# A change to a kernel

A Trainium2 kernel in raw Bass. Each change is traced through the code before it is run; then its result is given, and at the end why.

## The kernel

This version passes the check below. Parts that the changes do not touch are left out, as marked.

~~~python
import concourse.bass as bass
from concourse import mybir
import numpy as np
from collections import namedtuple
from contextlib import ExitStack, contextmanager
F32 = mybir.dt.float32
I32 = mybir.dt.int32
ALU = mybir.AluOpType
ACT = mybir.ActivationFunctionType
AX = mybir.AxisListType
MAX_OVER_PARTITIONS = bass.bass_isa.ReduceOp.max
P = 128
F = 128
H = 4
C = F // H
HID = 2 * F
ED = 32
R = 8
T = 8
STACK = P // 32
GE = T * P
# ... lines 22 to 27 stand in the diff
EPS = 1e-5
SOFTMAX_EPS = 1e-16
SLOPE = 0.2
SPREAD = 20.0
BIG = 3.0e38
Shapes = namedtuple("Shapes", "N E NT NP NW NG NB NBATCH BN")
Step = namedtuple("Step", "n slot visit group col base")
def shapes_of(n, e):
    nb = 7
    nbatch = n // (P * nb) + 1
    nbatch += 1 - nbatch % 2
    nt = nbatch * nb
    ng = -(-e // (GE * HALF)) * HALF
    return Shapes(n, e, nt, nt * P, nt * P + P, ng, nb, nbatch, nb * P)
def wait(eng, sem, value):
    if isinstance(value, int) and value <= 0:
        return
    eng.wait_ge(sem, value)
def drive(eng, sh, stages, fast):
    if not fast:
        with eng.Fori(0, sh.NG) as g:
            with eng.Fori(0, sh.NT) as k:
                for stage, lags in stages:
                    stage(*[Step(g * sh.NT + k, 0, g * sh.NT + k, g, k, k * P)] * len(lags))
        return
    def at(n, k, visit):
        for stage, lags in stages:
            steps = []
            for lag in lags:
                inside = not isinstance(n, int) or 0 <= n - lag < sh.NG
                steps.append(Step(n - lag, (k - lag) % RING, visit + (k - lag) // RING, n - lag, n - lag, None) if inside else None)
            if any(st is not None for st in steps):
                stage(*steps)
    most = max(max(lags) for _, lags in stages)
    for n in range(sh.NG + most):
        at(n, n % RING, n // RING)
def short(st):
    return st.slot % HALF, st.visit * (RING // HALF) + st.slot // HALF
def uses_before(i, k):
    return (i - k) // 2
def uses_of(sh, k):
    return (sh.NBATCH + 1 - k) // 2
def sweep(eng, sh, stages):
    def at(n, parity):
# ... lines 72 to 75 left out
    for n in range(peeled):
        at(n, n % 2)
    if sh.NBATCH > peeled:
        with eng.Fori(1, (sh.NBATCH - 1) // 2) as j:
            for step in (1, 2):
                at(j * 2 + step, step % 2)
    if max(lag for _, lag in stages) == 1:
        at(sh.NBATCH, sh.NBATCH % 2)
class Net:
    def __init__(self, nc, ctx, sh, ins, out):
        self.nc, self.ctx, self.sh, self.ins, self.out = nc, ctx, sh, ins, out
        self.phases = 0
        def sb(name, shape, dt=F32):
            return ctx.enter_context(nc.sbuf_tensor(name, shape, dt))
# ... lines 90 to 93 left out
        self.src_i = sb("src_i", [P, sh.NG, T], I32)
        self.rel_i = sb("rel_i", [P, sh.NG, T], I32)
# ... lines 96 to 107 left out
        self.base_i = sb("base_i", [1, sh.NG], I32)
        self.fits = sb("fits", [1, 1], I32)
        self.narrow = sb("narrow", [1, 1], I32)
        def dram(name, shape, dt=F32):
            return nc.dram_tensor(name, shape, dt, kind="Internal").ap()
        self.gat_table = dram("gat_table", (sh.NP, TAB))
        self.adc_table = dram("adc_table", (sh.NW, 2 * H))
        self.mlp_table = dram("mlp_table", (sh.NP, HID))
        self.rel_table = dram("rel_table", (sh.NP * R, F))
        self.rel_index = dram("rel_index", (P, sh.NG, T), I32)
@contextmanager
def phase(net, names, rings=()):
# ... lines 120 to 123 left out
    for n in rings:
        sems[n] = [nc.alloc_semaphore(f"{n}{i}{tag}") for i in range(RING)]
# ... lines 126 to 129 left out
        def sb(name, shape, dt=F32):
            return ctx.enter_context(nc.sbuf_tensor(name + tag, shape, dt))
# ... lines 132 to 142 left out
def one_tile(buf, t):
    return buf[:, bass.ds(t, 1), :].rearrange("p t f -> p (t f)")
# ... lines 145 to 175 left out
def normalise_on_act(nc, sh, out, buf, scale, shift, i):
    for t in range(sh.NB):
        tile = i * sh.NB + t
        last = nc.scalar.activation(one_tile(out, tile), one_tile(buf, tile), ACT.Identity,
                                    scale=scale[:, bass.ds(tile, 1)], bias=shift[:, bass.ds(tile, 1)])
    return last
def normalise_on_dve(nc, sh, out, buf, scale, shift, i):
    for t in range(sh.NB):
        tile = i * sh.NB + t
        last = nc.vector.tensor_scalar(one_tile(out, tile), one_tile(buf, tile), scale[:, bass.ds(tile, 1)],
                                       shift[:, bass.ds(tile, 1)], ALU.mult, ALU.add)
    return last
def prepare(net):
    nc, sh, a = net.nc, net.sh, net.ins
    names = ["loaded", "x_in", "combined", "turned", "turned_copied", "folded", "folded_copied",
             "checked", "check_copied", "check_turned", "index_in", "index_done", "index_out",
             "flag_max", "flag_row"]
    with phase(net, names) as s:
# ... lines 194 to 205 left out
        row = s.sb("row", [1, 2, TAB])
        tmp = s.sb("tmp", [P, 3])
        dst_i = s.sb("dst_i", [P, sh.NG, T], I32)
        src_i = net.src_i
        typ_i = s.sb("typ_i", [P, sh.NG, T], I32)
        rel = net.reld
# ... lines 212 to 214 left out
        slow_i = s.sb("slow_i", [P, sh.NT], I32)
# ... lines 216 to 221 left out
        def _(sp):
# ... lines 223 to 244 left out
            with nc.allow_non_contiguous_dma(reason="small weights, once"):
                for to, of in loads:
                    sp.dma_start(to, of).then_inc(s.loaded, 16)
                sp.dma_start(net.x[:, :, :], a["x"].rearrange("(t p) f -> p t f", p=P)).then_inc(s.x_in, 16)
                sp.wait_ge(s.index_done, 1)
                sp.dma_start(net.rel_index, net.rel_i[:, :, :]).then_inc(s.index_out, 16)
# ... lines 251 to 253 left out
        def _(dve):
# ... lines 255 to 268 left out
            nc.vector.memset(row[:, :, :], 0.0)
            dve.drain()
            mixed(row[:, 0, 0:F], [brow3[:, b, :] for b in range(3)])
# ... lines 272 to 285 left out
            nc.vector.tensor_copy(row[:, 0, AS:AS + 2 * H], pf[0:1, 64:64 + 2 * H])
            nc.vector.memset(row[:, :, ONE:ONE + 1], 1.0)
            nc.vector.scalar_tensor_tensor(net.rel_i[:, :, :].rearrange("p g t -> p (g t)"), src_i[:, :, :].rearrange("p g t -> p (g t)"),
                                           float(R), typ_i[:, :, :].rearrange("p g t -> p (g t)"), ALU.mult, ALU.add)
# ... lines 290 to 297 left out
            nc.vector.tensor_tensor(rel[:, :, :], dst_i[:, :, :], tiled(net.fast_base[:, :], sh.NG, T), ALU.subtract)
            dve.drain()
            flat = rel[:, :, :].rearrange("p g t -> p (g t)")
# ... lines 301 to 316 left out
        def _(pe):
# ... lines 318 to 325 left out
            nc.tensor.matmul(pr[:, 0:2 * TAB], net.ones_row[:, :], row[:, :, :].rearrange("p l c -> p (l c)"), start=True, stop=True)
# ... lines 327 to 329 left out
def turn_nodes(net, s, xb, xt, px):
    nc, sh = net.nc, net.sh
    def stage(i, k):
        wait(nc.gpsimd, s.x_turned, i - 1)
        nc.gpsimd.sem_inc(s.pool_passed, 1)
        nc.gpsimd.tensor_copy(xb[:, k, :, :], net.x[:, bass.ds(i * sh.NB, sh.NB), :]).then_inc(s.x_staged, 1)
# ... lines 336 to 346 left out
def gat_tables(net, layer, keep_self):
    nc, sh = net.nc, net.sh
    names = ["pool_passed", "x_staged", "x_turned", "xt_ready", "product", "half_product", "evacuated", "tab_done", "kept", "stored0", "stored1",
             "bound", "bound_all", "adc_done", "adc_stored", "zero_done", "sp_passed"]
    with phase(net, names) as s:
# ... lines 352 to 362 left out
        table = net.gat_table.rearrange("(t p) c -> p t c", p=P)
# ... lines 364 to 366 left out
        def _(act):
            def keep(i, k):
                act.wait_ge(s.tab_done, i + 1)
                nc.scalar.copy(net.h_self[:, bass.ds(i * sh.NB, sh.NB), :], tab[:, k, :, 0:F]).then_inc(s.kept, 1)
            sweep(act, sh, [(copy, 0)] + ([(keep, 1)] if keep_self else []))
        @s.block.tensor
        def _(pe):
            def multiply(i, k):
                pe.wait_ge(s.xt_ready, i + 1)
                for q, half in enumerate(halves(sh)):
# ... lines 377 to 383 left out
        def _(dve):
            nc.vector.memset(zeros[:, :], 0.0)
            dve.drain().then_inc(s.zero_done, 1)
            def evacuate(i, k):
# ... lines 388 to 390 left out
                for q, half in enumerate(halves(sh)):
# ... lines 392 to 394 left out
                nc.vector.tensor_copy(net.att[:, bass.ds(i * sh.NB, sh.NB), :], tab[:, k, :, AS:TAB])
# ... lines 396 to 420 left out
        def _(sp):
            def store(i, k):
                sp.wait_ge(s.tab_done, i + 1)
                sp.sem_inc(s.sp_passed, 1)
                sp.dma_start(table[:, bass.ds(i * sh.NB, sh.NB), :], tab[:, k, :, :]).then_inc(stored[k], 16)
            sp.wait_ge(s.zero_done, 1)
            sp.dma_start(net.adc_table[sh.NP:sh.NW, :], zeros[:, :]).then_inc(s.adc_stored, 16)
            sweep(sp, sh, [(store, 0)])
            sp.wait_ge(s.adc_done, 1)
            sp.dma_start(net.adc_table[0:sh.NP, :].rearrange("(t p) c -> p t c", p=P), net.adc[:, :, :]).then_inc(s.adc_stored, 16)
# ... lines 431 to 433 left out
def segment_max(net, keep_self):
    nc, sh, a = net.nc, net.sh, net.ins
    names = ["started", "loaded", "gathered", "spread_over", "head_done", "c_done", "c_stored", "sp_passed",
             "pool_passed", "dve_passed"]
    with phase(net, names) as s:
        idx = s.sb("idx", [P, T], I32)
        drow = s.sb("drow", [P, GE], I32)
        rows = s.sb("rows", [P, T, TAB])
# ... lines 442 to 448 left out
        def where_wide(eng, body):
            narrow = eng.value_load(net.narrow[0:1, 0:1], min_val=0, max_val=1)
            with eng.If(narrow == 0):
                body()
        @s.block.sync
        def _(sp):
            def body():
                with sp.Fori(0, sh.NG) as g:
                    wait(sp, s.head_done, g * H)
                    sp.sem_inc(s.sp_passed, 1)
                    sp.dma_start(idx[:, :], a["src_cols"][bass.ds(g, 1), :, :].rearrange("g p t -> p (g t)")).then_inc(s.loaded, 16)
                    sp.dma_start(drow[:, :], a["dst_rows"][bass.ds(g, 1), :].rearrange("g e -> (g e)").partition_broadcast(P)).then_inc(s.loaded, 16)
                sp.wait_ge(s.c_done, 1)
                sp.dma_start(net.adc_table[0:sh.NP, :].rearrange("(t p) c -> p t c", p=P), net.adc[:, :, :]).then_inc(s.c_stored, 16)
# ... lines 463 to 465 left out
        def _(pool):
            def body():
                with pool.Fori(0, sh.NG) as g:
                    pool.wait_ge(s.loaded, (g + 1) * 32)
                    pool.sem_inc(s.pool_passed, 1)
                    for t in range(T):
                        pool.indirect_dma_start(
                            out=rows[:, t, :], out_offset=None, in_=net.gat_table[:, :],
                            in_offset=bass.IndirectOffsetOnAxis(ap=idx[:, t:t + 1], axis=0),
                        ).then_inc(s.gathered, 16)
            where_wide(pool, body)
        @s.block.tensor
        def _(pe):
            def body():
                with pe.Fori(0, sh.NG) as g:
                    pe.wait_ge(s.gathered, (g + 1) * 16 * T)
                    for h in range(H):
                        wait(pe, s.head_done, g * H + h)
                        for t in range(T):
                            last = nc.tensor.matmul(p_as[:, t * P:(t + 1) * P], rows[:, t, AS + h:AS + h + 1].broadcast_to([P, P]),
# ... lines 486 to 489 left out
        def _(dve):
            def body():
                nc.vector.memset(most[:, :, :], -BIG)
                dve.drain()
                with dve.Fori(0, sh.NG) as g:
                    dve.wait_ge(s.loaded, (g + 1) * 32)
                    for h in range(H):
                        dve.wait_ge(s.spread_over, g * H + h + 1)
                        dve.sem_inc(s.dve_passed, 1)
                        with dve.Fori(0, sh.NT) as k:
                            nc.vector.tensor_tensor(iota_base[:, :], net.iota_col[:, :], net.slow_base[:, bass.ds(k, 1)], ALU.add)
                            dve.drain()
                            nc.vector.tensor_scalar(away[:, :], drow[:, :], iota_base[:, 0:1], -BIG, ALU.not_equal, ALU.mult)
                            dve.drain()
                            nc.vector.tensor_tensor(cand[:, :], away[:, :], p_as[:, :], ALU.add)
                            dve.drain()
                            nc.vector.tensor_reduce(best[:, :], cand[:, :], AX.X, ALU.max)
                            dve.drain()
                            nc.vector.tensor_tensor(most[:, bass.ds(k, 1), h], most[:, bass.ds(k, 1), h], best[:, :], ALU.max)
                            dve.drain()
                        dve.drain().then_inc(s.head_done, 1)
                if keep_self:
                    nc.vector.tensor_tensor(most[:, :, :], most[:, :, :], net.att[:, :, 0:H], ALU.max)
                    dve.drain()
                nc.vector.tensor_scalar(most[:, :, :], most[:, :, :], -BIG / 4, None, ALU.max)
                dve.drain()
                nc.vector.tensor_tensor(work[:, :, :], most[:, :, :], net.adc[:, :, 0:H], ALU.add)
                dve.drain()
                nc.vector.scalar_tensor_tensor(net.adc[:, :, H:2 * H], work[:, :, :], SLOPE, work[:, :, :], ALU.mult, ALU.max)
                dve.drain().then_inc(s.c_done, 1)
            where_wide(dve, body)
def pick(eng, net, program):
    if net.only is not None:
        program(net.only)
        return
    fits = eng.value_load(net.fits[0:1, 0:1], min_val=0, max_val=1)
    with eng.If(fits == 1):
        program(True)
    with eng.Else():
        program(False)
def window(eng, net, st, fast):
    if not fast:
        return st.base
    return eng.value_load(net.base_i[0:1, bass.ds(st.group, 1)], min_val=0, max_val=net.sh.NP - 1)
def base_column(net, st, fast):
    table = net.fast_base if fast else net.slow_base
    return table[:, bass.ds(st.col, 1)]
def edge_pass(net, kind):
    nc, sh, a = net.nc, net.sh, net.ins
# ... lines 539 to 545 stand in the diff
        idx = s.sb("idx", [P, T], I32)
        dsts = s.sb("dsts", [P, T], I32)
        rows = s.sb("rows", [P, RING, T, width])
        reld = s.sb("reld", [P, T])
        hot = s.sb("hot", [P, HALF, T, P])
        if gat:
            drow = s.sb("drow", [P, HALF, GE], I32)
            adw = s.sb("adw", [P, HALF, 2 * H])
            hot_t = s.sb("hot_t", [P, 2, GE])
            z = s.sb("z", [P, 2, T * H])
            z2 = s.sb("z2", [P, 2, T * H])
            sums = s.sb("sums", [P, 2, SUMS])
            p_adc = [s.ps(f"p_adc{k}", [P, T, 64]) for k in range(2)]
            p_sum = [s.ps(f"p_sum{k}", [P, 512]) for k in range(2)]
            p_turn = [s.ps(f"p_turn{k}", [P, 512]) for k in range(2)]
            p_keep = s.ps("p_keep", [P, 512])
            p_weight = s.ps("p_weight", [P, 2, T, H])
            p_base = p_keep[:, 2 * P:2 * P + 2]
        if mlp:
            eat = s.sb("eat", [P, HALF, T // STACK, P])
            w1e = s.sb("w1e", [P, STACK, HID])
            w1em = s.sb("w1em", [P, 1])
            gamma = s.sb("gamma", [P, HID])
            beta = s.sb("beta", [P, HID])
            junk = s.sb("junk", [P, T, HID])
            stats = s.sb("stats", [P, RING, 2, T])
            eps = s.sb("eps", [P, 1])
            minus_iota = s.sb("minus_iota", [P, P])
            p_pre = [s.ps(f"p_pre{k}", [P, T // 2, HID]) for k in range(2)]
# ... lines 575 to 581 stand in the diff
        table = net.gat_table if gat else net.mlp_table if mlp else net.rel_table
        indices = net.rel_index if rel else a["src_cols"].rearrange("g p t -> p g t")
        by_dve = T - HOT_ON_ACT if mlp else T
        def depth(fast, k):
            return k if fast else 1
        @s.block.sync
        def _(sp):
            def load(st, fast):
                half, _ = short(st)
                if gat:
                    wait(sp, s.turned_onehot, st.n - depth(fast, HALF) + 1)
                    wait(sp, s.adc_gathered, st.n - depth(fast, HALF) + 1)
                if mlp:
                    wait(sp, s.edge_product, 2 * (st.n - depth(fast, HALF) + 1))
                if not fast:
                    wait(sp, s.onehot, st.n)
                    wait(sp, s.summed, st.n)
                    wait(sp, s.gathered[0], st.n * 16 * T)
                    sp.sem_inc(s.sp_passed, 1)
                    sp.dma_start(idx[:, :], indices[:, bass.ds(st.group, 1), :].rearrange("p g t -> p (g t)")).then_inc(s.index_in, 16)
                    sp.dma_start(dsts[:, :], a["dst_cols"][bass.ds(st.group, 1), :, :].rearrange("g p t -> p (g t)")).then_inc(s.operands_in[half], 16)
                if gat:
# ... lines 604 to 609 stand in the diff
                sp.wait_ge(s.w1e_zero, 1)
                for j in range(STACK):
# ... lines 612 to 618 stand in the diff
            half, visit = short(st)
            wait(eng, s.operands_in[half], (visit + 1) * operands(fast))
        @s.block.gpsimd
        def _(pool):
            def gather(st, fast):
                if not fast:
                    pool.wait_ge(s.index_in, (st.n + 1) * 16)
# ... lines 626 to 632 stand in the diff
                    ).then_inc(s.gathered[st.slot], 16)
            pick(pool, net, lambda fast: drive(pool, sh, [(lambda st: gather(st, fast), [0])], fast))
        @s.block.vector
        def _(dve):
            def one_hot(st, fast):
                k, half = st.slot % 2, st.slot % HALF
                wait_operands(dve, st, fast)
                wait(dve, s.summed, st.n - depth(fast, HALF) + 1)
                if fast:
                    away = net.reld[:, st.group, 0:by_dve]
                else:
                    nc.vector.tensor_scalar(reld[:, :], dsts[:, :], base_column(net, st, fast), None, ALU.subtract)
                    dve.drain()
                    away = reld[:, 0:by_dve]
                nc.vector.tensor_tensor(hot[:, half, 0:by_dve, :], tiled(away, by_dve, P), over_tiles(p_iota[:, :], by_dve, P), ALU.is_equal).then_inc(s.onehot, 1)
                if gat:
                    wait(dve, s.adc_gathered, st.n - depth(fast, 2) + 1)
                    nc.vector.tensor_tensor(p_base[:, k:k + 1], net.iota_col[:, :], base_column(net, st, fast), ALU.add)
                    dve.drain()
                    nc.vector.tensor_tensor(hot_t[:, k, :], drow[:, half, :], p_base[:, k:k + 1].broadcast_to([P, GE]), ALU.is_equal).then_inc(s.turned_onehot, 1)
# ... lines 653 to 659 stand in the diff
                nc.vector.tensor_tensor(zk, rows[:, st.slot, :, AS:AS + H], p_adc[k][:, :, 0:H], ALU.add)
                dve.drain()
                nc.vector.scalar_tensor_tensor(z2[:, k, :], z[:, k, :], SLOPE, z[:, k, :], ALU.mult, ALU.max)
                dve.drain()
                nc.vector.tensor_tensor(zk, z2k, p_adc[k][:, :, H:2 * H], ALU.subtract)
                dve.drain()
                nc.vector.tensor_scalar(z[:, k, :], z[:, k, :], 0.0, None, ALU.min).then_inc(s.logits, 1)
            def weigh(st, fast):
                dve.wait_ge(s.weights_ready, st.n + 1)
                hr = rows[:, st.slot, :, 0:F].rearrange("p t (h c) -> p t h c", c=C)
# ... lines 670 to 676 stand in the diff
                    nc.vector.tensor_tensor(rows[:, st.slot, tt, :], rows[:, st.slot, tt, :], p_pre[half][:, :, :], ALU.add).then_inc(s.pre, 1)
            def scale(st, fast):
                dve.wait_ge(s.deviation, st.n + 1)
                nc.vector.reciprocal(stats[:, st.slot, 1, :], stats[:, st.slot, 0, :])
                dve.drain()
                for t in range(T):
                    nc.vector.scalar_tensor_tensor(rows[:, st.slot, t, :], rows[:, st.slot, t, :], stats[:, st.slot, 1, t:t + 1], p_affine[:, 0, :], ALU.mult, ALU.mult)
                dve.drain()
                nc.vector.tensor_tensor(rows[:, st.slot, :, :], rows[:, st.slot, :, :], over_tiles(p_affine[:, 1, :], T, HID), ALU.add).then_inc(s.scaled, 1)
            def add(st, fast):
                k = st.slot % 2
                first = window(dve, net, st, fast)
                if gat:
                    dve.wait_ge(s.sums_turned, st.n + 1)
                    part, dpart = net.acc[:, 0, bass.ds(first, P)], net.den[:, bass.ds(first, P)]
                    nc.vector.tensor_tensor(part, part, p_turn[k][:, 0:P], ALU.add)
                    nc.vector.tensor_tensor(dpart, dpart, p_turn[k][0:1 + H, P:2 * P], ALU.add)
                elif mlp:
                    dve.wait_ge(s.summed, st.n + 1)
                    part = net.acc[:, :, bass.ds(first, P)]
                    nc.vector.tensor_tensor(part, part, p_sum[k][:, :, :], ALU.add)
                else:
                    dve.wait_ge(s.summed, st.n + 1)
                    part = net.acc[:, 0, bass.ds(first, P)]
                    nc.vector.tensor_tensor(part, part, p_sum[k][:, 0:P], ALU.add)
                dve.drain().then_inc(s.added, 1)
            if mlp:
                nc.vector.memset(eps[:, :], EPS)
                nc.vector.tensor_scalar(minus_iota[:, :], net.iota_row[:, :], -1.0, None, ALU.mult)
                nc.vector.memset(w1e[:, :, :], 0.0)
                dve.drain().then_inc(s.w1e_zero, 1)
                dve.wait_ge(s.weights_in, 16 * (STACK + 2))
                nc.vector.tensor_copy(p_affine[:, 0, :], gamma[:, :])
                nc.vector.tensor_copy(p_affine[:, 1, :], beta[:, :])
                for j in range(STACK):
                    block = w1e[j * ED:(j + 1) * ED, j, :]
                    mean = w1em[j * ED:(j + 1) * ED, :]
                    nc.vector.tensor_reduce(mean, block, AX.X, ALU.add)
                    dve.drain()
                    nc.vector.tensor_scalar(mean, mean, -1.0 / HID, None, ALU.mult)
# ... lines 717 to 721 left out
            def program(fast):
                def of(stage):
                    return lambda *steps: stage(*steps, fast)
                if gat:
                    stages = [(of(logits), [1]), (of(one_hot), [0]), (of(weigh), [1]), (of(add), [2])]
                    if not fast:
                        stages = [(of(one_hot), [0]), (of(logits), [0]), (of(weigh), [0]), (of(add), [0])]
                elif mlp:
                    stages = [(of(one_hot), [0]), (of(pre), [0]), (of(add), [3]), (of(scale), [1])]
                    if not fast:
                        stages = [(of(one_hot), [0]), (of(pre), [0]), (of(scale), [0]), (of(add), [0])]
                else:
                    stages = [(of(one_hot), [0]), (of(add), [1])]
                drive(dve, sh, stages, fast)
            pick(dve, net, program)
        @s.block.scalar
        def _(act):
            def weights(st, fast):
                k = st.slot % 2
                act.wait_ge(s.logits, st.n + 1)
                wait(act, s.messages, st.n - depth(fast, 2) + 1)
                zk = z[:, k, :].rearrange("p (t h) -> p t h", h=H)
                nc.scalar.activation(rows[:, st.slot, :, AS:AS + H], zk, ACT.Exp)
                nc.scalar.activation(p_weight[:, k, :, :], zk, ACT.Exp).then_inc(s.weights_ready, 1)
            def copy_sums(st, fast):
                k = st.slot % 2
                act.wait_ge(s.summed, st.n + 1)
                wait(act, s.sums_turned, st.n - depth(fast, 2) + 1)
                nc.scalar.copy(sums[:, k, :], p_sum[k][:, 0:SUMS]).then_inc(s.sums_copied, 1)
            def square(st, fast):
                k = st.slot % 2
                wait(act, s.scaled, st.n - depth(fast, RING) + 1)
                for t in range(T):
                    if t % (T // 2) == 0:
                        act.wait_ge(s.pre, 2 * st.n + t // (T // 2) + 1)
                    nc.scalar.activation(junk[:, t, :], rows[:, st.slot, t, :], ACT.Square, accum_out=stats[:, st.slot, 0, t:t + 1])
                act.drain()
                nc.scalar.activation(stats[:, st.slot, 0, :], stats[:, st.slot, 0, :], ACT.Sqrt, scale=1.0 / HID, bias=eps[:, 0:1]).then_inc(s.deviation, 1)
            def one_hot(st, fast):
                act.wait_ge(s.onehot, st.n + 1)
                half = st.slot % HALF
                for t in range(by_dve, T):
                    nc.scalar.activation(hot[:, half, t, :], minus_iota[:, :], ACT.Abs, bias=net.reld[:, st.group, t:t + 1] if fast else reld[:, t:t + 1])
                act.drain()
                rest = hot[:, half, by_dve:T, :]
                nc.scalar.activation(rest, rest, ACT.Relu, scale=-1.0, bias=1.0).then_inc(s.onehot_rest, 1)
            def gelu(st, fast):
# ... lines 769 to 784 stand in the diff
                k, half = st.slot % 2, st.slot % HALF
                pe.wait_ge(s.turned_onehot, st.n + 1)
                wait_operands(pe, st, fast)
                wait(pe, s.logits, st.n - depth(fast, 2) + 1)
                for t in range(T):
                    last = nc.tensor.matmul(p_adc[k][:, t, 0:2 * H], hot_t[:, k, t * P:(t + 1) * P], adw[:, half, :], start=True, stop=True)
                last.then_inc(s.adc_gathered, 1)
            def edges(st, fast):
                ring = st.slot % HALF
                wait_operands(pe, st, fast)
                for half in range(2):
                    wait(pe, s.pre, 2 * st.n - 1 + half if fast else 2 * st.n)
                    for j in range(T // 2):
                        last = nc.tensor.matmul(p_pre[half][:, j, :], eat[:, ring, half, :], w1e[:, j, :], start=True, stop=True)
                    last.then_inc(s.edge_product, 1)
            def add_up(st, fast):
                k, half = st.slot % 2, st.slot % HALF
                if gat:
                    pe.wait_ge(s.messages, st.n + 1)
                    wait(pe, s.sums_copied, st.n - depth(fast, 2) + 1)
                    for t in range(T):
                        last = nc.tensor.matmul(p_sum[k][:, 0:SUMS], hot[:, half, t, :], rows[:, st.slot, t, 0:SUMS], start=(t == 0), stop=(t == T - 1))
                elif mlp:
                    pe.wait_ge(s.hidden, st.n + 1)
                    pe.wait_ge(s.onehot_rest, st.n + 1)
                    wait(pe, s.added, st.n - depth(fast, 2) + 1)
                    for b in range(2):
                        for t in range(T):
# ... lines 813 to 819 stand in the diff
                last.then_inc(s.summed, 1)
            def turn(st, fast):
                k = st.slot % 2
                pe.wait_ge(s.sums_copied, st.n + 1)
                wait(pe, s.added, st.n - depth(fast, 2) + 1)
                nc.tensor.transpose(p_turn[k][:, 0:P], sums[:, k, 0:F], net.ident[:, :])
                nc.tensor.transpose(p_turn[k][0:1 + H, P:2 * P], sums[:, k, ONE:SUMS], net.ident[:, :]).then_inc(s.sums_turned, 1)
            def program(fast):
                def of(stage):
                    return lambda *steps: stage(*steps, fast)
                if gat:
                    stages = [(of(turn), [2]), (of(spread_adc), [0]), (of(add_up), [1])]
                    if not fast:
                        stages = [(of(spread_adc), [0]), (of(add_up), [0]), (of(turn), [0])]
                elif mlp:
                    stages = [(of(edges), [0]), (of(add_up), [2 if fast else 0])]
                else:
                    stages = [(of(add_up), [0])]
                drive(pe, sh, stages, fast)
            pe.wait_ge(s.always, 1)
            pick(pe, net, program)
def gat_finish(net, last):
    nc, sh, a = net.nc, net.sh, net.ins
    names = ["vec_in", "staged", "turned", "used", "self_logits", "self_weights", "self_done", "variance", "rooted",
             "inner_normed", "factors", "act_normed", "dve_normed", "stored", "sp_passed"]
    with phase(net, names) as s:
        accb = s.sb("accb", [P, 2, sh.NB, P])
        denb = s.sb("denb", [1 + H, 2, sh.NB, P])
        six = s.sb("six", [P, sh.NT, 6])
        work = s.sb("work", [P, 4, sh.NT])
        scale = s.sb("scale", [P, sh.NT])
        shift = s.sb("shift", [P, sh.NT])
        rd = s.sb("rd", [P, sh.NB, H])
        share = s.sb("share", [P, sh.NB, H])
        if last:
            vec = s.sb("vec", [P, 3, F])
            e = s.sb("e", [P, sh.NT, H])
            loop_logit = s.sb("loop_logit", [P, sh.NT, H])
        o = s.sb("o", [P, sh.NT, F])
        pa = [s.ps(f"pa{k}", [P, 8, P]) for k in range(2)]
# ... lines 860 to 864 left out
        def _(sp):
            if not last:
                return
            for k, name in enumerate(("bias", "gamma", "beta")):
                sp.dma_start(vec[:, k, :], a[f"L3_gnn_{name}"].partition_broadcast(P)).then_inc(s.vec_in, 16)
            def store(i):
                sp.dma_start(out[:, bass.ds(i * nb, nb), :], net.x[:, bass.ds(i * nb, nb), :]).then_inc(s.stored, 16)
            with sp.Fori(0, on_act) as i:
                sp.wait_ge(s.act_normed, i + 1)
                sp.sem_inc(s.sp_passed, 1)
                store(i)
            if on_act < sh.NBATCH:
                sp.wait_ge(s.dve_normed, 1)
                sp.sem_inc(s.sp_passed, 1)
# ... lines 879 to 882 left out
        def _(pool):
# ... lines 884 to 886 left out
            with pool.Fori(0, sh.NBATCH) as i:
                own = net.h_self[:, bass.ds(i * nb, nb), :].rearrange("p t (h c) -> p t h c", c=C)
                nc.gpsimd.tensor_tensor(own, own, e[:, bass.ds(i * nb, nb), :].unsqueeze(3).broadcast_to([P, nb, H, C]), ALU.mult).then_inc(s.self_done, 1)
        @s.block.scalar
        def _(act):
# ... lines 892 to 894 left out
            def stage(i, k):
                wait(act, s.turned, i - 1)
                nc.scalar.copy(accb[:, k, :, :], net.acc[:, 0, bass.ds(i * sh.BN, sh.BN)].rearrange("p (t n) -> p t n", n=P))
                nc.scalar.copy(denb[:, k, :, :], net.den[:, bass.ds(i * sh.BN, sh.BN)].rearrange("p (t n) -> p t n", n=P))
# ... lines 899 to 920 left out
        def _(dve):
# ... lines 922 to 934 left out
            def divide(i, k):
                tiles = bass.ds(i * nb, nb)
# ... lines 937 to 962 left out
            if last:
                norm_factors(nc, s, 1, scale[:, :], shift[:, :], six, work)
                with dve.Fori(0, sh.NBATCH) as i:
                    tiles = bass.ds(i * nb, nb)
# ... lines 967 to 980 left out
def mlp_tables(net):
    nc, sh, a = net.nc, net.sh, net.ins
    names = ["w_in", "w_done", "pool_passed", "x_staged", "x_turned", "xt_ready", "product", "half_product", "evacuated",
             "stored0", "stored1", "sp_passed"]
    with phase(net, names) as s:
# ... lines 986 to 993 left out
        table = net.mlp_table.rearrange("(t p) c -> p t c", p=P)
# ... lines 995 to 1005 left out
        def _(pe):
            def multiply(i, k):
                pe.wait_ge(s.xt_ready, i + 1)
                for q, half in enumerate(halves(sh)):
# ... lines 1010 to 1017 left out
        def _(dve):
            def evacuate(i, k):
                wait(dve, stored[k], uses_before(i, k) * 16)
                for q, half in enumerate(halves(sh)):
# ... lines 1022 to 1034 left out
        def _(sp):
            def store(i, k):
                sp.wait_ge(s.evacuated, 2 * i + 2)
                sp.sem_inc(s.sp_passed, 1)
                sp.dma_start(table[:, bass.ds(i * sh.NB, sh.NB), :], tab[:, k, :, :]).then_inc(stored[k], 16)
# ... lines 1040 to 1044 left out
def mlp_finish(net):
    nc, sh, a = net.nc, net.sh, net.ins
    names = ["w_in", "w2_turned", "w2_copied", "w2u", "w2u_ready", "pool_passed", "x_staged", "x_turned", "sums_staged", "xt_ready", "product", "read",
             "variance", "rooted", "normed", "scaled", "activated", "factors", "act_passed"]
    with phase(net, names) as s:
# ... lines 1050 to 1069 left out
        def _(sp):
            for to, of in [(w2[:, :, :], a["L1_gnn_W2"].rearrange("(k p) o -> p k o", p=P)),
# ... lines 1072 to 1076 left out
                sp.dma_start(to, of).then_inc(s.w_in, 16)
# ... lines 1078 to 1081 left out
        def _(act):
            def stage_sums(i, k):
                wait(act, s.product, i - 1)
                for b in range(2):
                    nc.scalar.copy(sums[:, k, b, :, :], net.acc[:, b, bass.ds(i * sh.BN, sh.BN)].rearrange("p (t n) -> p t n", n=P))
# ... lines 1087 to 1090 left out
            def gelu(i, k):
                act.wait_ge(s.scaled, i + 1)
                act.sem_inc(s.act_passed, 1)
                nc.scalar.activation(o[:, bass.ds(i * nb, nb), :], o[:, bass.ds(i * nb, nb), :], ACT.Gelu).then_inc(s.activated, 1)
# ... lines 1095 to 1122 left out
        def _(dve):
            def join(i, k):
                tiles = bass.ds(i * nb, nb)
# ... lines 1126 to 1128 left out
                for t in range(nb):
                    tile = one_tile(o, i * nb + t)
                    nc.vector.scalar_tensor_tensor(tile, w2u[:, 2, :], net.degree[:, bass.ds(i * nb + t, 1)], tile, ALU.mult, ALU.add)
                dve.drain()
                moments(nc, sh, six, o, i)
            def affine(i, k):
                tiles = bass.ds(i * nb, nb)
# ... lines 1136 to 1139 left out
                dve.drain().then_inc(s.scaled, 1)
            def residual(i, k):
                tiles = bass.ds(i * nb, nb)
# ... lines 1143 to 1161 left out
def rel_tables(net):
    nc, sh, a = net.nc, net.sh, net.ins
    names = ["w_in", "folded", "pool_passed", "x_staged", "x_turned", "xt_ready", "product", "read", "gate_product", "gate_logits", "gate_ready",
             "bias_product", "bias_copied",
             "dve_scaled", "act_scaled", "stored0", "stored1", "sp_passed"]
    with phase(net, names) as s:
        w = s.sb("w", [P, R, F])
        b = s.sb("b", [P, R, F])
        gw = s.sb("gw", [P, R, F])
        wg = s.sb("wg", [P, R])
        bg = s.sb("bg", [1, R])
        gb = s.sb("gb", [1, R])
        work = s.sb("work", [P, R, F])
        bg_all = s.sb("bg_all", [P, R])
        logit = s.sb("logit", [P, 2, sh.NB, R])
        xb = s.sb("xb", [P, 2, sh.NB, F])
        xt = s.sb("xt", [P, 2, sh.NB, P])
        gate = s.sb("gate", [P, 2, sh.NB, R])
        tab = s.sb("tab", [P, 2, sh.NB, R, F])
        px = s.ps("px", [P, 8, P])
        ph = [s.ps(f"ph{k}", [P, R, F]) for k in range(2)]
        pg = [s.ps(f"pg{k}", [P, sh.NB, 64]) for k in range(2)]
        stored = [s.stored0, s.stored1]
        table = net.rel_table.rearrange("(t p r) f -> t p (r f)", p=P, r=R)
# ... lines 1186 to 1189 left out
        def _(pool):
            def stage(i, k):
                wait(pool, s.x_turned, i - 1)
                pool.sem_inc(s.pool_passed, 1)
                nc.gpsimd.tensor_copy(xb[:, k, :, :], net.x[:, bass.ds(i * sh.NB, sh.NB), :]).then_inc(s.x_staged, 1)
# ... lines 1195 to 1197 left out
        def _(act):
# ... lines 1199 to 1202 left out
            def gates(i, k):
# ... lines 1204 to 1207 left out
                for t in range(sh.NB):
                    act.wait_ge(s.read, i * sh.NB + t + 1)
                    for r in range(by_dve, R):
# ... lines 1211 to 1214 left out
        def _(pe):
# ... lines 1216 to 1221 left out
            def multiply(i, k):
                pe.wait_ge(s.xt_ready, i + 1)
                wait(pe, s.gate_logits, i - 1)
                for t in range(sh.NB):
                    last = nc.tensor.matmul(pg[k][:, t, 0:R], xt[:, k, t, :], wg[:, :], start=True, stop=True)
# ... lines 1227 to 1236 left out
            nc.tensor.matmul(pg[0][:, 0, 0:R], net.ones_row[:, :], bg[:, :], start=True, stop=True).then_inc(s.bias_product, 1)
# ... lines 1238 to 1240 left out
        def _(dve):
            def fill(i, k):
                dve.wait_ge(s.gate_product, i + 1)
                wait(dve, s.gate_ready, i - 1)
                nc.vector.tensor_tensor(logit[:, k, :, :], pg[k][:, :, 0:R], over_tiles(bg_all[:, :], sh.NB, R), ALU.add).then_inc(s.gate_logits, 1)
# ... lines 1246 to 1265 left out
            nc.vector.tensor_copy(bg_all[:, :], pg[0][:, 0, 0:R])
# ... lines 1267 to 1269 left out
        def _(sp):
            def store(i, k):
                for t in range(sh.NB):
                    sp.wait_ge(s.dve_scaled, i * sh.NB + t + 1)
                    sp.wait_ge(s.act_scaled, i * sh.NB + t + 1)
                    sp.sem_inc(s.sp_passed, 1)
                    sp.dma_start(table[bass.ds(i * sh.NB + t, 1), :, :].rearrange("t p c -> p (t c)"),
                                 tab[:, k, t, :, :].rearrange("p r f -> p (r f)")).then_inc(stored[k], 16)
            for to, of in [(w[:, :, :], a["L2_gnn_W"].rearrange("r i o -> i r o")),
                           (b[:, :, :], a["L2_gnn_bias_term"].rearrange("r o -> (r o)").partition_broadcast(P).rearrange("p (r o) -> p r o", r=R)),
                           (gw[:, :, :], a["L2_gnn_gate_weight"].rearrange("r o q -> (r o q)").partition_broadcast(P).rearrange("p (r o) -> p r o", r=R)),
                           (gb[:, :], a["L2_gnn_gate_bias"].rearrange("r q -> (r q)").unsqueeze(0))]:
                sp.dma_start(to, of).then_inc(s.w_in, 16)
# ... lines 1283 to 1285 left out
def rel_finish(net):
    nc, sh, a = net.nc, net.sh, net.ins
    names = ["w_in", "pool_passed", "x_staged", "x_turned", "sums_staged", "xt_ready", "product", "read", "variance", "rooted", "factors"]
    with phase(net, names) as s:
# ... lines 1290 to 1309 left out
        def _(act):
            def stage_sums(i, k):
                wait(act, s.product, i - 1)
                nc.scalar.copy(sums[:, k, :, :], net.acc[:, 0, bass.ds(i * sh.BN, sh.BN)].rearrange("p (t n) -> p t n", n=P)).then_inc(s.sums_staged, 1)
# ... lines 1314 to 1330 left out
        def _(dve):
            def residual(i, k):
                tiles = bass.ds(i * nb, nb)
# ... lines 1334 to 1343 left out
def build(nc, sh, ins, out, only=None):
    with ExitStack() as ctx:
        net = Net(nc, ctx, sh, ins, out)
        net.only = only
        prepare(net)
        gat_tables(net, 0, keep_self=False)
        segment_max(net, keep_self=False)
        edge_pass(net, "gat")
        gat_finish(net, last=False)
# ... lines 1353 to 1356 left out
        edge_pass(net, "rel")
        rel_finish(net)
        net.h_self = ctx.enter_context(nc.sbuf_tensor("h_self", [P, sh.NT, F], F32))
        gat_tables(net, 1, keep_self=True)
        segment_max(net, keep_self=True)
        edge_pass(net, "gat")
        gat_finish(net, last=True)
# ... lines 1364 to 1368 left out
def layout(sh, inputs):
# ... lines 1370 to 1378 left out
    arrays["x"] = padded(np.asarray(inputs["x"]), sh.NP, 0)
# ... lines 1380 to 1393 left out
def program(nc, inputs, only=None):
    sh = shapes_of(inputs["x"].shape[0], inputs["src"].shape[0])
# ... lines 1396 to 1399 left out
    out = nc.dram_tensor("out", (sh.NP, F), F32, kind="ExternalOutput").ap()
    build(nc, sh, aps, out, only)
    return arrays
def kernel(**inputs):
# ... lines 1404 to 1406 left out
    arrays = program(nc, inputs)
    r = run_bass_kernel_spmd(nc, [arrays], core_ids=[0])
    return r.results[0]["out"][:inputs["x"].shape[0]]
~~~

## The check

Each version is built for the chip and then run in the instruction-level simulator with its race detector on. The run must end, and the outputs must be finite and agree with the reference within bounds. A version can fail by a data race, a semaphore race, a deadlock, NaN or inf, wrong values, a read of memory that it has not written, or a refusal by the build. The simulator fills memory that was never written with NaN and refuses most reads of bytes that still belong to an earlier tile. The race detector takes semaphore waits and drains, with what follows from them, as order. Queue order serves between TensorE's matmuls and transposes, except in the row-tile case below; on another engine it does not order a compute instruction's write after an earlier compute instruction's read, whatever the distance. It also counts as data races, when nothing orders them, two engines on one PSUM bank and 32-partition quadrant, reads included; two matmuls from different row tiles of one tiling mode into one bank and quadrant; and two Pool instructions in which different Q7 cores both read or both write the same 16 partitions, the cores being counted from each operand's start partition. A wait on an engine's compute instruction covers its earlier compute instructions. Most reads of SBUF or PSUM bytes last written under another tensor's name are refused, padding included.

## Change 1, to the kernel above

~~~diff
--- before.py
+++ after.py
@@ -22,6 +22,7 @@
 HOT_ON_ACT = 3
 RING = 8
 HALF = 4
+BY_ROWS = 4
 ONE, AS = F, F + 1
 TAB = AS + 2 * H
 SUMS = AS + H
@@ -539,7 +540,8 @@
     gat, mlp, rel = (kind == k for k in ("gat", "mlp", "rel"))
     names = ["always", "weights_in", "onehot", "turned_onehot", "adc_gathered", "logits", "weights_ready",
              "messages", "summed", "sums_copied", "sums_turned", "added", "edge_product", "pre",
-             "scaled", "hidden", "index_in", "w1e_zero", "deviation", "onehot_rest", "pool_passed", "sp_passed"]
+             "scaled", "hidden", "index_in", "w1e_zero", "deviation", "onehot_rest", "pool_passed", "sp_passed",
+             "row_index0", "row_index1", "by_row", "rows_read"]
     width = TAB if gat else HID if mlp else F
     rings = ["operands_in", "gathered"]
     with phase(net, names, rings) as s:
@@ -575,7 +577,16 @@
             p_sum = [s.ps(f"p_sum{k}", [P, 2, P]) for k in range(2)]
             p_affine = s.ps("p_affine", [P, 2, HID])
         if rel:
+            idx_row = s.sb("idx_row", [1, 2, P], I32)
+            row_index = [s.row_index0, s.row_index1]
             p_sum = [s.ps(f"p_sum{k}", [P, 512]) for k in range(2)]
+        def by_rows(st, fast):
+            return rel and fast and st.n % BY_ROWS == BY_ROWS - 1
+        def arrived(eng, st, fast):
+            many = sum(T - by_rows(Step(m, 0, 0, 0, 0, None), fast) for m in range(st.n % RING, st.n + 1, RING)) if fast else (st.visit + 1) * T
+            wait(eng, s.gathered[st.slot], many * 16)
+            if by_rows(st, fast):
+                eng.wait_ge(s.by_row, (st.n // BY_ROWS + 1) * 16 * P)
         if not gat:
             p_keep = s.ps("p_keep", [P, 512])
         p_iota = p_keep[:, 0:P]
@@ -604,6 +615,10 @@
                     first = window(sp, net, st, fast)
                     sp.dma_start(drow[:, half, :], a["dst_rows"][bass.ds(st.group, 1), :].rearrange("g e -> (g e)").partition_broadcast(P)).then_inc(s.operands_in[half], 16)
                     sp.dma_start(adw[:, half, :], net.adc_table[bass.ds(first, P), :]).then_inc(s.operands_in[half], 16)
+                if by_rows(st, fast):
+                    visit = st.n // BY_ROWS
+                    wait(sp, s.rows_read, visit - 1)
+                    sp.dma_start(idx_row[:, visit % 2, :], net.rel_index[:, st.group:st.group + 1, T - 1].rearrange("p g -> g p")).then_inc(row_index[visit % 2], 16)
                 if mlp:
                     sp.dma_start(eat[:, half, :, :], a["edge_t"][bass.ds(st.group, 1), :, :, :].rearrange("g k h e -> k (g h) e")).then_inc(s.operands_in[half], 16)
             if mlp:
@@ -612,7 +627,8 @@
                     sp.dma_start(w1e[j * ED:(j + 1) * ED, j, :], a["L1_gnn_W1"][F:F + ED, :]).then_inc(s.weights_in, 16)
                 sp.dma_start(gamma[:, :], a["L1_gnn_g1"].partition_broadcast(P)).then_inc(s.weights_in, 16)
                 sp.dma_start(beta[:, :], a["L1_gnn_be1"].partition_broadcast(P)).then_inc(s.weights_in, 16)
-            pick(sp, net, lambda fast: drive(sp, sh, [(lambda st: load(st, fast), [0])], fast))
+            with nc.allow_non_contiguous_dma(reason="the indices of one tile in a row"):
+              pick(sp, net, lambda fast: drive(sp, sh, [(lambda st: load(st, fast), [0])], fast))
         def operands(fast):
             return (32 if gat else 16 if mlp else 0) + (0 if fast else 16)
         def wait_operands(eng, st, fast):
@@ -626,7 +642,7 @@
                 wait(pool, s.summed, st.n - depth(fast, RING) + 1)
                 pool.sem_inc(s.pool_passed, 1)
                 of = net.rel_i if rel else net.src_i
-                for t in range(T):
+                for t in range(T - by_rows(st, fast)):
                     pool.indirect_dma_start(
                         out=rows[:, st.slot, t, :], out_offset=None, in_=table[:, :],
                         in_offset=bass.IndirectOffsetOnAxis(ap=of[:, st.group, t:t + 1] if fast else idx[:, t:t + 1], axis=0),
@@ -653,7 +669,7 @@
             def logits(st, fast):
                 k = st.slot % 2
                 dve.wait_ge(s.adc_gathered, st.n + 1)
-                dve.wait_ge(s.gathered[st.slot], (st.visit + 1) * 16 * T)
+                arrived(dve, st, fast)
                 wait(dve, s.weights_ready, st.n - depth(fast, 2) + 1)
                 zk = z[:, k, :].rearrange("p (t h) -> p t h", h=H)
                 z2k = z2[:, k, :].rearrange("p (t h) -> p t h", h=H)
@@ -670,7 +686,7 @@
                 wt = p_weight[:, st.slot % 2, :, :].unsqueeze(3).broadcast_to([P, T, H, C])
                 nc.vector.tensor_tensor(hr, hr, wt, ALU.mult).then_inc(s.messages, 1)
             def pre(st, fast):
-                dve.wait_ge(s.gathered[st.slot], (st.visit + 1) * 16 * T)
+                arrived(dve, st, fast)
                 for half in range(2):
                     dve.wait_ge(s.edge_product, 2 * st.n + half + 1)
                     tt = slice(half * T // 2, (half + 1) * T // 2)
@@ -769,16 +785,32 @@
                 k = st.slot % 2
                 act.wait_ge(s.scaled, st.n + 1)
                 nc.scalar.activation(rows[:, st.slot, :, :], rows[:, st.slot, :, :], ACT.Gelu).then_inc(s.hidden, 1)
+            def gather_rows(st, fast):
+                if not by_rows(st, fast):
+                    return
+                visit = st.n // BY_ROWS
+                wait(act, s.summed, st.n - depth(fast, RING) + 1)
+                act.wait_ge(row_index[visit % 2], (visit // 2 + 1) * 16)
+                for q in range(0, P, 32):
+                    _, at = nc.values_load_multi_w_load_instructions(idx_row[0:1, visit % 2, q:q + 32], engines=[mybir.EngineType.Activation], min_val=0,
+                                                                     max_val=sh.NP * R - 1, skip_runtime_bounds_check_because="an index of the table")
+                    for j, v in enumerate(at):
+                        last = act.dma_start(rows[q + j:q + j + 1, st.slot, T - 1, :], table[bass.ds(v, 1), :])
+                        last.then_inc(s.by_row, 16)
+                act.sem_inc(s.rows_read, 1)
             def program(fast):
                 def of(stage):
                     return lambda *steps: stage(*steps, fast)
+                if rel:
+                    if fast:
+                        drive(act, sh, [(of(gather_rows), [0])], fast)
+                    return
                 if gat:
                     stages = [(of(weights), [1]), (of(copy_sums), [1])]
                 else:
                     stages = [(of(one_hot), [0]), (of(square), [0]), (of(gelu), [1 if fast else 0])]
                 drive(act, sh, stages, fast)
-            if not rel:
-                pick(act, net, program)
+            pick(act, net, program)
         @s.block.tensor
         def _(pe):
             def spread_adc(st, fast):
@@ -813,7 +845,7 @@
                             last = nc.tensor.matmul(p_sum[k][:, b, :], rows[:, st.slot, t, b * F:(b + 1) * F], hot[:, half, t, :], start=(t == 0), stop=(t == T - 1))
                 else:
                     pe.wait_ge(s.onehot, st.n + 1)
-                    pe.wait_ge(s.gathered[st.slot], (st.visit + 1) * 16 * T)
+                    arrived(pe, st, fast)
                     wait(pe, s.added, st.n - depth(fast, 2) + 1)
                     for t in range(T):
                         last = nc.tensor.matmul(p_sum[k][:, 0:P], rows[:, st.slot, t, :], hot[:, half, t, :], start=(t == 0), stop=(t == T - 1))
~~~

### Trace

1. The diff, hunk by hunk.
- Constants: `BY_ROWS = 4` is added.
- `edge_pass` names: `row_index0`, `row_index1`, `by_row` and `rows_read` are added.
- `if rel:` gains `idx_row` [1, 2, 128] I32, 1024 bytes per partition. The helpers `by_rows` and `arrived` are new.
- Sync `load`: on every fourth rel group, it loads 128 indices from `net.rel_index` into `idx_row[:, visit % 2, :]`, raising `row_index[visit % 2]`.
- Sync `pick` is wrapped in `allow_non_contiguous_dma`.
- Pool `gather`: loops over `T - by_rows(st, fast)` tiles.
- DVE `logits` and `pre`, and PE `add_up` (rel), call `arrived` in place of the `gathered` wait.
- Scalar: `gather_rows` issues 128 row DMAs into `rows[q + j, slot, 7, :]`, each `.then_inc(s.by_row, 16)`. `pick` on ACT now runs for rel too.

2. Does `arrived` keep the old counts for gat and mlp? `by_rows` begins with `rel and fast`, so it returns False and `T - False` is 8. For n=0 the range(0, 1, 8) gives 8 tiles, and the wait is 128. For n=8 the range (0, 8) gives 16, so 256. That equals `(st.visit + 1) * 16 * T`. On the slow path the `else` expression is used, so the symbolic `st.n` never reaches `range`. The six fields of `Step(m, 0, 0, 0, 0, None)` match the namedtuple. Unchanged.

3. Rel counts on `gathered`. Slots 3 and 7 always hold groups with n % 4 == 3. At n=3, Pool issues 7 DMAs, giving 112, and `many` = 7 gives a wait for 112. At n=11, the range (3, 11) gives 14, a wait for 224, and Pool has issued 14. Slot 0 keeps 128 per use. The next use of a slot is issued only after `summed` reaches n-7, so no later gather can fill an earlier count. Counts agree.

4. The index load. `net.rel_index[:, g:g+1, T-1]` is [128, 1], and `"p g -> g p"` makes it [1, 128]; `idx_row[:, visit % 2, :]` is [1, 128]. Both are I32. `rel_index` is written in `prepare` from `rel_i`, raising `index_out`; the lines that would wait on it are left out. The slow path reads the same tensor already. Its element order matches: tile T-1, partition p, so row p of the destination gets index p, as the indirect gather did with `of[:, group, 7:8]`.

5. Is `idx_row` overwritten too soon? Visit 0 (n=3) and visit 1 (n=7) write halves 0 and 1 with no wait. Visit 2 (n=11) waits for `rows_read` >= 1. ACT raises that after its four value loads of visit 0, and visit 3 needs 2. The loads read into registers, and the address registers, not `idx_row`, feed the later DMAs. On `row_index0`, visit 0 is awaited at 16 and visit 2 at 32. The increment of visit 2 is issued only after `rows_read` is 1, which follows ACT's wait for 16. So each parity semaphore has one load in flight, and those waits are unambiguous.

6. Do the row DMAs overwrite bytes still in use? ACT has `wait(act, s.summed, st.n - 7)`. At n=11 that is `summed` >= 4, so group 3 in slot 3 was read by PE. Pool's gathers write tiles 0 to 6 of the slot and ACT tile 7, so the writers are disjoint. Each DMA moves [1, 128] from `table[bass.ds(v, 1), :]` to one SBUF partition, on ACT's queue, fp32 to fp32, with no cast. A legal transfer.

7. Can the `by_row` wait be met by the wrong increments? PE at n=3 runs `eng.wait_ge(s.by_row, (3 // 4 + 1) * 16 * P)`, which is 2048. Visit 0 issues 128 DMAs with 16 each, exactly 2048. Visit 1 (n=7) issues another 128 on the same semaphore. The question is whether visit 1's DMAs can be in flight while PE still awaits visit 0's.

8. ACT before visit 1: `wait(act, s.summed, 7 - 8 + 1)` is a wait for 0, which `wait` skips. `row_index1` >= 16 comes from Sync's load at n=7. In fast rel, Sync has no other wait before it: the gat and mlp waits are not taken, the `not fast` block is skipped, and `wait(sp, s.rows_read, 0)` is skipped. Neither ACT nor Sync waits for `by_row` or for PE's group 3. So ACT can issue visit 1's 128 DMAs directly after visit 0's.

9. The Trainium skill, on DMA semaphores, states that a transfer's engines finish independently, that completion is not FIFO per issuing engine, and that two DMAs in flight sharing one semaphore can satisfy an earlier threshold through the later one's completions. Here `by_row` may stand at 2048 with, say, 127 transfers of visit 0 and one of visit 1 landed. Issue on one ACT queue does not repair that. PE could then read a row of `rows[:, 3, 7, :]` not yet written.

10. Does it recur later? Visit 2 (n=11) needs `summed` >= 4, which follows PE's wait for 2048, so it cannot mix with visit 0. But visit 1's wait at n=7 for 4096 can be met in part by visit 2's increments, since `summed` >= 4 says nothing of group 7. Neighbouring visits overlap throughout. With NG a multiple of 4, only NG = 4 would give a single visit; the input size is not printed, but a graph of more than 4096 edges gives NG >= 8.

11. Many DMAs of one visit on one semaphore are harmless alone, because the full sum is awaited. It is the second visit that spoils it. `gathered` and `operands_in` are per-slot and `row_index` is per parity, whereas `by_row` is one semaphore for slots 3 and 7.

12. Remaining places. `act.sem_inc(s.rows_read, 1)` has one engine incrementing and Sync waiting for growing values. Four more semaphores against the 256 on the core, of which some are reserved, are few. Register use is 32 values per load call; whether the allocator reuses them is not printed. ACT on the slow path returns with no instruction; the other engines' slow waits do not need ACT in rel.

13. Weighing. Counts, shapes and `idx_row` reuse hold. The shared `by_row` semaphore with two visits in flight is present on the fast path on every run with at least two visits. It would be reported as a wait that different increments can meet, first at PE's wait for 2048. A data race on `rows` is its consequence, and a register refusal at build is possible but unsupported. The forecast is a semaphore race.

Verdict before the run: it fails with a semaphore race (chance of passing: 13 in 100).

### Result

The version failed with a semaphore race.

~~~text
SemaphoreRace: PE (I-57815) waits for semaphore $124 by_row_10 >= 2048, which can be met by Activation (I-34359) (incremented it to 16), Activation (I-34364) (incremented it to 32), Activation (I-34369) (incremented it to 48), Activation (I-34374) (incremented it to 64), Activation (I-34379) (incremented it to 80), Activation (I-34384) (incremented it to 96), Activation (I-34389) (incremented it to 112), Activation (I-34394) (incremented it to 128), Activation (I-34399) (incremented it to 144), Activation (I-34404) (incremented it to 160), Activation (I-34409) (incremented it to 176), Activation (I-34414) (incremented it to 192), Activation (I-34419) (incremented it to 208), Activation (I-34424) (incremented it to 224), Activation (I-34429) (incremented it to 240), Activation (I-34434) (incremented it to 256), Activation (I-34439) (incremented it to 272), Activation (I-34444) (incremente
~~~

## Trying a fix

Steps 7 to 9 found it: PE I-57815's wait for by_row_10 >= 2048 is group 3's. Activation I-34359 to I-34439 (16 to 272) are listed; the message is cut inside I-34444, before any count above 2048. Each parity needs its own semaphore, as `row_index` has.

~~~diff
--- before.py
+++ after.py
@@ -542,5 +542,5 @@
              "messages", "summed", "sums_copied", "sums_turned", "added", "edge_product", "pre",
              "scaled", "hidden", "index_in", "w1e_zero", "deviation", "onehot_rest", "pool_passed", "sp_passed",
-             "row_index0", "row_index1", "by_row", "rows_read"]
+             "row_index0", "row_index1", "by_row0", "by_row1", "rows_read"]
     width = TAB if gat else HID if mlp else F
     rings = ["operands_in", "gathered"]
@@ -580,4 +580,5 @@
             idx_row = s.sb("idx_row", [1, 2, P], I32)
             row_index = [s.row_index0, s.row_index1]
+            by_row = [s.by_row0, s.by_row1]
             p_sum = [s.ps(f"p_sum{k}", [P, 512]) for k in range(2)]
         def by_rows(st, fast):
@@ -587,5 +588,6 @@
             wait(eng, s.gathered[st.slot], many * 16)
             if by_rows(st, fast):
-                eng.wait_ge(s.by_row, (st.n // BY_ROWS + 1) * 16 * P)
+                visit = st.n // BY_ROWS
+                eng.wait_ge(by_row[visit % 2], (visit // 2 + 1) * 16 * P)
         if not gat:
             p_keep = s.ps("p_keep", [P, 512])
@@ -797,5 +799,5 @@
                     for j, v in enumerate(at):
                         last = act.dma_start(rows[q + j:q + j + 1, st.slot, T - 1, :], table[bass.ds(v, 1), :])
-                        last.then_inc(s.by_row, 16)
+                        last.then_inc(by_row[visit % 2], 16)
                 act.sem_inc(s.rows_read, 1)
             def program(fast):
~~~

Visits 0 and 2 share `by_row0`. Visit 2's row DMAs follow ACT's wait for `summed` >= 4, hence PE's wait for 2048; visits 1 and 3 follow the same pattern through `summed` >= 8. Each wait then counts only its own parity's completed visits. One more semaphore is taken. The main remaining risk is a fault hidden behind the first, such as the ordering of ACT's register loads of `idx_row` before `rows_read`. Chance of passing: 77 in 100.

The patched version passed the check.

The run confirms that a semaphore per parity ends the race, in the simulator only (the patched version was not run on a chip). It cures the fault and gives nothing up: batches of opposite parity may still overlap. The forecast's worry about ACT's register loads of `idx_row` raised no error. The four hunks work as one and none was tested alone. No other printed semaphore of the change shows the same slip.

## Why change 1 failed

The rule is in the Trainium skill's page on DMA: completion is not FIFO per issuing engine, and DMAs in flight that share a semaphore can satisfy an earlier threshold. Before the change, tile 7 came by Pool's gather and was counted on `gathered[st.slot]`, whose next use waits for `summed` from the slot's previous group. A chip would be exposed as well: PE could read `rows[:, 3, 7, :]` before a row had landed.

The trace in hindsight. The forecast was right. Steps 7 to 9 decided it, and step 10 correctly extends it to visits 1 and 2.

Step 11 is false in "`gathered` and `operands_in` are per-slot": `operands_in` is used as `s.operands_in[half]`, with half = slot % 4, so slots 3 and 7 share index 3. Fast rel puts nothing on it, so the finding stands.

The patched version's passing run settles step 13's doubt about a register refusal, and the doubts about `rel_index` (step 4, left-out lines) and register reuse (step 12), for the build and simulator only. Step 13's data race on `rows` would be a consequence of the same fault; the patched version shows none.

To carry over. When a change adds batches of DMAs counted on one semaphore, find the wait that holds the next batch back until either the consumer has passed its threshold for the previous one or all of the previous batch has landed. If the ring guard permits two batches in flight, as `summed` does here with slots 3 and 7, one cumulative count cannot tell them apart.
